# A change to a kernel

A Trainium2 kernel in raw Bass. Each change is traced through the code before it is run; then its result is given, and at the end why.

## The kernel

This version passes the check below. Parts that the changes do not touch are left out, as marked.

~~~python
import concourse.bass as bass
from concourse import mybir
from contextlib import ExitStack
f32 = mybir.dt.float32
bf16 = mybir.dt.bfloat16
i32 = mybir.dt.int32
ACT = mybir.ActivationFunctionType
ALU = mybir.AluOpType
AX = mybir.AxisListType
B, NPATCH, S, D = 32, 64, 65, 256
T = B * S
KC = D // 128
GS = 4
GT = GS * S
NG = B // GS
FT = 416
# ... lines 17 to 19 left out
INNER = HEADS * DH
# ... lines 21 to 23 left out
LN_EPS = 1e-5
# ... lines 25 to 46 left out
        at = 4 + 2 * (t % 2)
# ... lines 48 to 50 left out
    scale, eps = (1.0 + LN_EPS, k.EPS[:, 7:8]) if twice else (1.0, k.EPS[:, 0:1])
    k.norms += 1
    with ExitStack() as st:
        def sb(name, shape):
            return st.enter_context(nc.sbuf_tensor(f"{name}_{k.norms}", shape, f32))
# ... lines 56 to 166 left out
        G = GS * NPATCH
# ... lines 168 to 235 left out
    p, kind, j = phase_tile(n)
    g, h = p // 2, p % 2
    at = kind * INNER + h * 512 + j * 128
    for c in range(KC):
        mm = nc.tensor.matmul(bank[:, 0:GT], k.WQKV[:, c, at:at + 128], k.XN[:, c, g * GT:(g + 1) * GT],
                              start=(c == 0), stop=(c == KC - 1))
    return mm
def attention_fixed_point(nc, k):
# ... lines 244 to 249 left out
    with ExitStack() as st:
        def sb(name, shape, dt=f32):
            return st.enter_context(nc.sbuf_tensor(name, shape, dt))
# ... lines 253 to 381 left out
        def _(act):
            def split(n):
                act.wait_ge(k.filled, n + 1)
                if is_value(n):
                    p, i = n // PAIRS, n % PAIRS - 4
                    if n >= 3:
                        act.wait_ge(k.rounded, queries_before(n - 2))
                        act.wait_ge(k.v_rounded, values_before(n - 2))
                    nc.scalar.activation(C[:, n % 3], lin[n % 2][:, :, 0:GT], ACT.Relu, bias=minus_half).then_inc(k.relued, 1)
                    if values_before(n):
                        act.wait_ge(k.moved, n if i else n - 4)
                    nc.scalar.activation(VN[:, :, :], lin[n % 2][:, :, 0:GT], ACT.Relu, bias=minus_half,
                                         scale=-1.0).then_inc(k.v_split, 1)
                else:
                    if queries_before(n) >= 2:
                        act.wait_ge(k.moved, n - 1)
                    nc.scalar.activation(SG[:, queries_before(n) % 2], lin[n % 2][:, :, 0:GT], ACT.Sign).then_inc(k.signed, 1)
            for v in SLOTS:
# ... lines 400 to 429 left out
                if unit(v - 3):
# ... lines 431 to 434 left out
                    nc.scalar.activation(by_row(PT[:, u % 2]), ST[0:S, :, 0:GT], ACT.Identity,
                                         bias=minus_magic[0:S]).then_inc(k.copied, 1)
                for n in todo[1:]:
                    split(n)
                if projection_of(v):
# ... lines 440 to 447 left out
                    nc.scalar.activation(ZN[:, i % 2], misc[:, 0:GT], ACT.Relu, bias=ZB[:, 1, m:m + 1],
                                         scale=-1.0).then_inc(k.biased, 1)
        @block.gpsimd
        def _(pool):
            def high(dst, ap):
# ... lines 453 to 477 left out
        def _(dve):
# ... lines 479 to 490 left out
            def low(n):
# ... lines 492 to 556 left out
def ffn_piecewise(nc, k, stores):
    NH = 8
    PP = NH // 2
# ... lines 560 to 563 left out
    with ExitStack() as st:
        def sb(name, shape):
            return st.enter_context(nc.sbuf_tensor(name, shape, f32))
        X = sb("f0_moved", [128, 2, 2, FT])
# ... lines 568 to 573 left out
        HID = sb("f0_hidden", [128, 2 * PP, 2, FT])
        OQ = sb("f0_out", [128, KC, FT])
# ... lines 576 to 608 left out
        def _(act):
            def evict(n):
# ... lines 611 to 613 left out
                for r in range(2):
                    m = 2 * (n % PP) + r
                    done = nc.scalar.activation(X[:, n % 2, r], k.ps[2 * (n % 2) + r][:, 0:FT], ACT.Identity, bias=k.F0B[:, m:m + 1])
# ... lines 617 to 627 left out
        def _(dve):
# ... lines 629 to 653 left out
            def output(t):
                h = k.H[:, :, t * FT:(t + 1) * FT]
                dve.wait_ge(k.projected, t + 1)
                for m in range(KC):
                    done = nc.vector.tensor_scalar(OQ[:, m, :], k.ps[4 + 2 * (t % 2) + m][:, 0:FT], k.F0B[:, NH + m:NH + m + 1],
# ... lines 659 to 671 left out
def attention_softmax(nc, k):
# ... lines 673 to 676 left out
    with ExitStack() as st:
        def sb(name, shape, dt=f32):
            return st.enter_context(nc.sbuf_tensor(name, shape, dt))
# ... lines 680 to 700 left out
        def _(pe):
# ... lines 702 to 705 left out
            def scores(v):
# ... lines 707 to 711 left out
                for j in range(4):
                    for r in range(2):
                        rows = slice(r * 64, r * 64 + 64)
# ... lines 715 to 759 left out
            turned = projections = 0
# ... lines 761 to 781 left out
        def _(act):
            def evict(n):
                p, kind, j = phase_tile(n)
# ... lines 785 to 854 left out
def gated_slots(nc, k, E, WG, bias, store):
# ... lines 856 to 859 left out
    NH = 8
# ... lines 861 to 863 left out
    with ExitStack() as st:
        def sb(name, shape, dt=f32):
            return st.enter_context(nc.sbuf_tensor(name, shape, dt))
        LE = sb("logits_expert_major", [128, 2, GT])
        L = sb("logits", [S, B, E])
        KEY = sb("gate_key", [S, B, E])
# ... lines 870 to 873 left out
        KM = sb("gate_keymax", [S, B])
# ... lines 875 to 877 left out
        ROW = sb("slot_row", [128, S])
# ... lines 879 to 881 left out
        HID = sb("f2_hidden", [128, NH, T])
# ... lines 883 to 892 left out
        def _(pe):
# ... lines 894 to 924 left out
            for h in range(2):
                for c in range(KC):
                    for q in range(4):
                        at = (B // 4 * q + GS * h) * S
# ... lines 929 to 971 left out
        def _(dve):
            chain = [0]
            def link(ins):
                chain[0] += 1
                ins.then_inc(k.moved, 1)
                dve.wait_ge(k.moved, chain[0])
# ... lines 978 to 1037 left out
            nc.vector.tensor_tensor(L[:, :, :], L[:, :, :], DEN[:, :].unsqueeze(1).to_broadcast([S, B, E]),
                                    ALU.mult).then_inc(k.routed, 1)
# ... lines 1040 to 1044 left out
            for n in range(N):
                t, m = n // NH, n % NH
                dve.wait_ge(k.bonded, n + 1)
                nc.vector.tensor_tensor(HID[:, m, cols[t]], HID[:, m, cols[t]], spread[n % 4][:, 0:FT], ALU.mult).then_inc(k.hidden, 1)
# ... lines 1049 to 1054 left out
        def _(sp):
            rows = store.rearrange("b e s -> (b e) s")
            back = SEL[:, :].rearrange("p (b s) -> p b s", s=S)
            each = B // NR
            for j in range(NR):
                sp.wait_ge(k.gated, j + 1)
                sp.dma_start(rows[j * 128:(j + 1) * 128, :], WT[:, j, :]).then_inc(k.stored, 16)
                sp.wait_ge(k.stored, stored + 16 * (j + 1))
                sp.dma_start(back[:, j * each:(j + 1) * each], store[j * each:(j + 1) * each].rearrange("b e s -> e b s")).then_inc(k.selected, 16)
    nc.all_engine_barrier(sems_to_clear=k.step_sems)
NE = 8
CH = 128
NCH = (T + CH - 1) // CH
TILE = 256
SLOT_ROUND = 1.5 * 2.0 ** 23
def sorted_tiles(K):
    return (K * T - NE) // TILE + NE
def experts_sorted(nc, k, kind, K, WG, bias, weights, WIDTH, NF1):
    PAIR = kind == "swiglu"
    NT = sorted_tiles(K)
    VB = 2 if PAIR else 1
    k.mixtures += 1
# ... lines 1077 to 1082 stand in the diff
        M = [sb(f"route_max{i}", [CH, NCH]) for i in range(2)]
        KM = sb("route_keymax", [CH, NCH])
        IND = sb("route_indicator", [CH, NCH, NE])
# ... lines 1086 to 1124 stand in the diff
                    mm = nc.tensor.transpose(k.ps[2 + c % 4][0:n, x * 128:(x + 1) * 128], k.XN[:, x, at:at + n], k.IDENT[:, :])
                mm.then_inc(k.transposed, 1)
            pe.wait_ge(k.routed, 1)
            nc.tensor.matmul(k.ps[0][:, 0:NCH * NE], k.ROUTE[:, 0:128], flat(IND[:, :, :]), start=True, stop=False)
# ... lines 1129 to 1140 stand in the diff
                                                 XS[:, j % 3, a, x * 128:(x + 1) * 128], k.IDENT[:, :])
                mm.then_inc(k.turned, 1)
            def first(j, q):
                w = W[j % 3]
                n = j * NF1 + q
                if n >= 4:
                    pe.wait_ge(k.hidden, n - 3)
                else:
                    pe.wait_ge(k.evicted, NCH)
# ... lines 1150 to 1156 left out
            def second(j):
                w = W[j % 3]
                pe.wait_ge(k.hidden, (j + 1) * NF1)
                if j >= 2:
                    pe.wait_ge(k.out_moved, j - 1)
                else:
                    pe.wait_ge(k.indexed, 2)
# ... lines 1164 to 1179 left out
            for c, (at, n) in enumerate(tokens_of):
                pe.wait_ge(k.combined, c + 1)
                if c >= 2:
                    pe.wait_ge(k.added, c - 1)
                for x in range(KC):
                    mm = nc.tensor.transpose(k.ps[2 + c % 2][:, x * CH:x * CH + n], CB[0:n, c % 2, x * 128:(x + 1) * 128],
                                             k.IDENT[0:n, 0:n])
                mm.then_inc(k.weighted, 1)
        @block.scalar
        def _(act):
            def evict(c):
# ... lines 1191 to 1196 stand in the diff
                    act.wait_ge(k.centred, 1)
                    if PAIR:
                        nc.scalar.activation(M[1][:, :], M[1][:, :], ACT.Exp).then_inc(k.exped, 1)
                    else:
                        nc.scalar.activation(L[:, :, :], L[:, :, :], ACT.Exp).then_inc(k.exped, 1)
            for j in range(NT):
                act.wait_ge(k.turned, j + 1)
                if j >= 2:
                    act.wait_ge(k.summed, (j - 1) * NF1)
                nc.scalar.activation(XG[:, j % 2].rearrange("p x t -> p (x t)"), k.ps[0][:, 0:KC * TILE],
                                     ACT.Copy).then_inc(k.lifted, 1)
                for q in range(NF1):
                    n = j * NF1 + q
                    act.wait_ge(k.summed, n + 1)
                    if PAIR:
                        if n >= 2:
                            act.wait_ge(k.hidden, n - 1)
                        nc.scalar.activation(SU[:, n % 2], tile_banks(j, q)[:, 0:TILE], ACT.Silu).then_inc(k.signed, 1)
                    else:
                        if j >= 2 and q == 0:
                            act.wait_ge(k.projected, j - 1)
                        b = OB + q
# ... lines 1219 to 1228 stand in the diff
            chain = [0]
            def link(ins):
                chain[0] += 1
                ins.then_inc(k.moved, 1)
                dve.wait_ge(k.moved, chain[0])
            def per_expert(m):
                return m.unsqueeze(2).to_broadcast([CH, NCH, NE])
            def per_chunk(e):
                return e.unsqueeze(1).to_broadcast([CH, NCH, NE])
# ... lines 1238 to 1258 stand in the diff
                link(nc.vector.scalar_tensor_tensor(L[:, :, :], O[0][:, :, :], NEG, L[:, :, :], ALU.mult, ALU.add))
                first_max(O[1][:, :, :], L[:, :, :], M[1][:, :])
                link(nc.vector.tensor_tensor(IND[:, :, :], O[0][:, :, :], O[1][:, :, :], ALU.add))
                nc.vector.tensor_tensor(M[1][:, :], M[1][:, :], M[0][:, :], ALU.subtract).then_inc(k.centred, 1)
                link(nc.vector.tensor_tensor(IND[:, :, :], IND[:, :, :], per_expert(k.ROUTE[:, 128:128 + NCH]), ALU.mult))
            else:
                link(nc.vector.reduce_max(M[0][:, :], L[:, :, :], AX.X))
                nc.vector.tensor_tensor(L[:, :, :], L[:, :, :], per_expert(M[0][:, :]), ALU.subtract).then_inc(k.centred, 1)
# ... lines 1267 to 1280 left out
            nc.vector.tensor_copy(KM[:, 0:1], SCAN[:, 1, 16, 0:1]).then_inc(k.routed, 1)
            if PAIR:
# ... lines 1283 to 1285 left out
                link(nc.vector.tensor_tensor(M[1][:, :], M[1][:, :], M[0][:, :], ALU.mult))
            dve.wait_ge(k.spread, 2)
            link(nc.vector.tensor_scalar(TN[:, 0], k.ps[1][:, 0:NE], 1.0 / TILE, 0.5 - 0.5 / TILE, ALU.mult, ALU.add))
            link(nc.vector.tensor_scalar(TN[:, 0], TN[:, 0], SLOT_ROUND, -SLOT_ROUND, ALU.add, ALU.add))
            earlier = k.ROUTE[:, 145:209].rearrange("p (e f) -> p e f", f=NE)
# ... lines 1291 to 1313 stand in the diff
                else:
                    b2 = W[j % 3][:, OB + NF1:OB + NF1 + D]
                    nc.vector.tensor_tensor(YT[:, j % 3], k.ps[6 + j % 2][:, 0:2 * D].rearrange("p (a d) -> p a d", d=D),
                                            b2.unsqueeze(1).to_broadcast([CH, 2, D]), ALU.add).then_inc(k.out_moved, 1)
            for j in range(NT):
                if PAIR:
                    for q in range(NF1):
# ... lines 1321 to 1324 left out
                        nc.vector.tensor_tensor(HID[:, j % 2, q, :], SU[:, n % 2], tile_banks(j, q)[:, TILE:2 * TILE],
                                                ALU.mult).then_inc(k.hidden, 1)
# ... lines 1327 to 1329 left out
                    move(j - 1)
            move(NT - 1)
# ... lines 1332 to 1338 stand in the diff
                nc.vector.tensor_tensor(h, h, k.ps[2 + c % 2][:, 0:KC * CH].rearrange("p (x t) -> p x t", t=CH)[:, :, 0:n],
# ... lines 1340 to 1367 stand in the diff
                    if not PAIR:
# ... lines 1369 to 1383 stand in the diff
    PAD = S + LAGS - 1
    SLOTS = 12
    QUADS = LAGS // 4
# ... lines 1387 to 1389 left out
    with ExitStack() as st:
        def sb(name, shape, dt=f32):
            return st.enter_context(nc.sbuf_tensor(name, shape, dt))
# ... lines 1393 to 1406 left out
        def rows(ap, m):
            return ap[:, m * GS:(m + 1) * GS, :]
# ... lines 1409 to 1412 left out
        def whole(ap, x):
            return ap[:, x % 2].rearrange("p (m b) s -> p m (b s)", m=KC)
        def done(x, i):
# ... lines 1416 to 1420 left out
        def _(pe):
            def disp(x):
# ... lines 1423 to 1428 left out
                mm.then_inc(k.filled, 1)
            def turn(x):
                pe.wait_ge(k.evicted, done(x, 0))
# ... lines 1432 to 1471 left out
            def quad(g, j):
                half, i = j // 4, j % 4
                at = (3 - i) * 8
# ... lines 1475 to 1604 left out
        def _(dve):
            def combine(g, half):
# ... lines 1607 to 1611 left out
                nc.vector.scalar_tensor_tensor(lg, SIG[:, :, :], -5.0, banks(4 * half), ALU.mult, ALU.add).then_inc(k.combined, 1)
            def centre(g, s):
# ... lines 1614 to 1617 left out
                nc.vector.reduce_max(top, got.rearrange("p m j h -> p m h j"), AX.X).then_inc(k.maxed, 1)
# ... lines 1619 to 1621 left out
                nc.vector.tensor_tensor(WS[:, s], got,
                                        top.unsqueeze(2).to_broadcast([S, KC, LAGS, 8]), ALU.subtract).then_inc(k.shifted, 1)
# ... lines 1624 to 1636 left out
            nc.vector.tensor_scalar(HB[:, 0:1], k.A2B[:, 5:6], 0.5, None, ALU.mult).then_inc(k.offset, 1)
# ... lines 1638 to 1640 left out
            for g in range(NG):
                dve.wait_ge(k.evicted, done(g, 5))
                for n, lag in enumerate(LAG):
                    w = S - lag
                    at = QUADS * g + n // 4
                    slot = (LAGS * g + n) % SLOTS
                    if at >= 3:
                        dve.wait_ge(k.bonded, at - 2)
                    nc.vector.scalar_tensor_tensor(U[:, slot, 0, :, 0:w], ASs[:, g % 2, :, 0:w], k.POS[:, lag:lag + 1],
                                                   BSs[:, g % 2, :, lag:S], ALU.add, ALU.add).then_inc(k.added, 1)
                    if n == 0:
                        dve.wait_ge(k.evicted, done(g, 6))
                    if n not in ON_POOL:
                        nc.vector.tensor_tensor(U[:, slot, 1, :, 0:w], ADs[:, g % 2, :, 0:w], BDs[:, g % 2, :, lag:S],
                                                ALU.add).then_inc(k.gated, 1)
                    if g:
                        if n == 8:
# ... lines 1658 to 1664 stand in the diff
            combine(NG - 1, 1)
            for s in range(GS):
                centre(NG - 1, s)
# ... lines 1668 to 1674 stand in the diff
                    sp.dma_start(skewed[g * GS + s].rearrange("(m t c) -> t m c", m=KC, c=(PAD + 1) * 8)[:, :, 0:LAGS * 8],
                                 WS[:, s].rearrange("p m j h -> p m (j h)")).then_inc(k.loaded, 16)
            sp.wait_ge(k.loaded, 16 * GS * NG)
# ... lines 1678 to 1681 left out
        mm = nc.tensor.matmul(out[r:r + 32, :], V32[:, s, 8 * c + h, :], PT[:, h * S:(h + 1) * S],
                              start=(h % 2 == 0), stop=(h % 2 == 1))
    return mm
def windows_out(nc, k, skewed):
# ... lines 1686 to 1688 left out
    with ExitStack() as st:
        def sb(name, shape, dt=f32):
            return st.enter_context(nc.sbuf_tensor(name, shape, dt))
        V32 = sb("wo_v", [S, RING, HEADS, 32])
        WD = sb("wo_weights", [S, RING, KC, S * 8])
        WH = sb("wo_weights_by_head", [S, 2, KC, 8, S])
# ... lines 1695 to 1716 left out
        def _(pe):
            def values(b):
# ... lines 1719 to 1723 left out
                mm.then_inc(k.filled, 1)
# ... lines 1725 to 1780 left out
        def _(dve):
            def pairs(ap):
                return ap.rearrange("p (a e w) -> p a e w", e=2, w=DH3)
            def normalise(b):
# ... lines 1785 to 1789 left out
                for m in range(KC):
                    done = nc.vector.tensor_tensor(WH[:, b % 2, m], wd[:, m], total[:, m].unsqueeze(2).to_broadcast([S, 8, S]), ALU.mult)
                done.then_inc(k.multiplied, 1)
            dve.wait_ge(k.padded, 1)
            for v in SLOTS:
                b = v // 2 + 1
                if v % 2 == 0 and b < B:
# ... lines 1797 to 1800 left out
                    for e in range(2):
                        done = nc.vector.tensor_tensor(v32[:, :, e, DH3 * e:DH3 * e + DH3], pairs(val[0:S, 0:D])[:, :, e, :],
# ... lines 1803 to 1839 left out
def attention_narrow(nc, k):
    W = 2 * GT
    SLOTS = range(-GS, UNITS + 13)
    with ExitStack() as st:
        def sb(name, shape, dt=f32):
            return st.enter_context(nc.sbuf_tensor(name, shape, dt))
# ... lines 1846 to 1874 left out
        def _(pe):
            def product(n):
                kind, what = products[n]
# ... lines 1878 to 1887 left out
                elif kind == "v":
                    g, c = what // 2, what % 2
                    for s in range(GS):
                        at = g * GT + s * S
# ... lines 1892 to 1948 left out
        def _(act):
            n = 0
            for v in SLOTS:
# ... lines 1952 to 1962 left out
                for kind, what in products_of(v):
                    n += 1
                    if kind in "qk":
# ... lines 1966 to 1969 left out
                        nc.scalar.activation(QK[:, what % 2, i, :], lin[:, 0:GT], ACT.Identity,
                                             bias=k.A3B[:, 2 * i + c:2 * i + c + 1]).then_inc(k.evicted, 1)
# ... lines 1972 to 1997 left out
        def _(dve):
# ... lines 1999 to 2002 left out
            for v in SLOTS:
# ... lines 2004 to 2011 left out
                if unit(v - 1):
# ... lines 2013 to 2016 left out
                    nc.vector.reduce_sum(SUM[:, u % 2], by_head(SM[:, u % 4]), AX.X).then_inc(k.rowsum, 1)
                if unit(v):
                    dve.wait_ge(k.masked, v + 1)
                    nc.vector.reduce_max(MX[:, v % 2], by_head(SM[:, v % 4]), AX.X).then_inc(k.maxed, 1)
# ... lines 2021 to 2023 left out
                if unit(v):
                    dve.wait_ge(k.maxed, v + 1)
                    nc.vector.tensor_tensor(by_head(SM[:, v % 4]), by_head(SM[:, v % 4]),
                                            MX[:, v % 2].unsqueeze(2).to_broadcast([S, 8, S]), ALU.subtract).then_inc(k.centred, 1)
                for kind, what in products_of(v):
                    n += 1
                    if kind == "v":
                        c = what % 2
                        dve.wait_ge(k.filled, n)
# ... lines 2033 to 2035 left out
                        bias = k.A3VB[:, c * 128:(c + 1) * 128].rearrange("p (a e w) -> p a e w", e=2, w=DH3)
# ... lines 2037 to 2040 left out
                    if kind == "o":
                        g, m = what
                        h = k.H[:, m, g * GT:(g + 1) * GT]
                        dve.wait_ge(k.filled, n)
# ... lines 2045 to 2052 left out
STEP_SEMS = ("filled evicted summed centred squared varied rooted inverted normed shifted xg "
             "moved rounded scored exped probs out_moved weighted out_done projected signed clipped "
             "score_signed score_moved score_done out_signed score_clipped multiplied prob_moved "
             "out_clipped biased added floored gelu0 gelu1 subtracted quantised offset masked maxed "
# ... lines 2057 to 2063 stand in the diff
        k = Ctx()
        k.d = d
        k.mixtures = k.stores = k.first_loads = 0
        k.norms = 0
        def sb(name, shape, dt=f32):
            return ctx.enter_context(nc.sbuf_tensor(name, shape, dt))
        def sem(name):
            return ctx.enter_context(nc.semaphore(name))
        k.H = sb("residual", [128, KC, T])
        k.XN = sb("normed_x", [128, KC, T])
# ... lines 2074 to 2089 left out
        k.IDENT = sb("identity", [128, 128])
        k.MASK = sb("causal_mask", [S, S])
        k.small_loads = [(k.A0B[:, :], d["attn0_b"]), (k.F0B[:, :], d["ffn0_b"]), (k.A1LN[:, :], d["attn1_ln"]),
# ... lines 2093 to 2099 stand in the diff
        k.TRI = sb("earlier_in_block", [128, k.TB * k.TB])
        k.EX, k.EXB = k.WA[0:16, 6144:7168], sb("expert_rows_bf16", [16, 1024], bf16)
        A2 = {"disp": [128, KC, D], "val": [128, KC, D], "proj": [128, KC, D]}
        A2.update({n: [128, 128] for n in ("strain", "nstrain", "wj", "wi", "wdam", "state")})
        k.A2W = {n: sb(f"attn2_{n}", shape)[tuple(slice(None) for _ in shape)] for n, shape in A2.items()}
# ... lines 2105 to 2112 left out
        k.ZEROS = k.WB[0:S, 4096:4096 + (S + LAGS) * HEADS]
# ... lines 2114 to 2130 left out
        k.ps = [k.PS[:, i] for i in range(8)]
        (k.filled, k.evicted, k.summed, k.centred, k.squared, k.varied, k.rooted, k.inverted,
         k.normed, k.shifted, k.xg, k.moved, k.rounded, k.scored, k.exped, k.probs, k.out_moved, k.weighted,
         k.out_done, k.projected, k.signed, k.clipped, k.score_signed, k.score_moved, k.score_done,
         k.out_signed, k.score_clipped, k.multiplied, k.prob_moved, k.out_clipped, k.biased, k.added,
         k.floored, k.gelu0, k.gelu1, k.subtracted, k.quantised, k.offset, k.masked, k.maxed, k.rowsum,
         k.transposed, k.copied, k.gated, k.hidden, k.loaded, k.prefetched, k.padded, k.bonded,
# ... lines 2138 to 2149 stand in the diff
        k.attn_loaded = [(k.attn_w, 32), (k.attn_w, 64)]
        k.ffn0_w = sem("ffn0_weights_loaded")
        k.ffn0_loaded = (k.ffn0_w, 32)
        k.gate_w, k.a2_w, k.a2f_w, k.a3_w = (sem(n) for n in ("router_loaded", "attn2_loaded", "ffn2_loaded", "attn3_loaded"))
        k.zeroed, k.first_expert, k.selected = sem("zeroed"), sem("first_expert_loaded"), sem("selected")
        k.expert_w = [k.expert_w0, k.expert_w1, k.expert_w2]
# ... lines 2156 to 2164 stand in the diff
                sp.dma_start(dst, d[n]).then_inc(k.gate_w, 16)
        def load_attn1(sp):
            load_attn(sp, 1)
            for dst, n in k.a2_list:
                sp.dma_start(dst, d[n]).then_inc(k.a2_w, 16)
        def zero_stores(sp):
# ... lines 2171 to 2178 stand in the diff
            sp.dma_start(k.F2W2, d["f2w2"].rearrange("k p n -> p k n")).then_inc(k.a2f_w, 16)
            sp.dma_start(k.A3W, d["a3w"].rearrange("k p n -> p k n")).then_inc(k.a3_w, 16)
# ... lines 2181 to 2189 left out
        layernorm(nc, k, k.H, k.XN, loads=load_tables)
        attention_fixed_point(nc, k)
        layernorm(nc, k, k.H, k.XN, loads=load_attn1)
        ffn_piecewise(nc, k, zero_stores)
        layernorm(nc, k, k.H, k.XN, k.A1LN, twice=True)
        attention_softmax(nc, k)
        layernorm(nc, k, k.H, k.XN, loads=load_late)
# ... lines 2197 to 2210 left out
def laid_out(x):
    import numpy as np
    def chunks(w):
# ... lines 2214 to 2240 left out
    def every(b):
        return np.tile(b, 128 // b.size)
    def rows(b, n=S):
        return np.ascontiguousarray(np.broadcast_to(b, (n, b.size)))
    f = np.float32
    for i, w in ((1, x["L1_ffn_Wg"]), (2, x["L2_ffn_wg"]), (3, x["L3_ffn_Wg"])):
        a[f"wg{i}"] = inner(np.pad(w, ((0, 0), (0, 32 - w.shape[1]))))
    a["bg2"], a["bg3"] = rows(x["L2_ffn_bg"]), rows(x["L3_ffn_bg"], 128)
# ... lines 2249 to 2256 stand in the diff
    tb = np.arange(TRI_BLOCK)
    a["tri"] = rows((tb[None, :] < tb[:, None]).reshape(-1), 128).astype(f)
# ... lines 2259 to 2306 left out
~~~

## The check

Each version is built for the chip and then run in the instruction-level simulator with its race detector on. The run must end, and the outputs must be finite and agree with the reference within bounds. A version can fail by a data race, a semaphore race, a deadlock, NaN or inf, wrong values, a read of memory that it has not written, or a refusal by the build. The simulator fills memory that was never written with NaN and refuses most reads of bytes that still belong to an earlier tile.

## Change 1, to the kernel above

~~~diff
--- before.py
+++ after.py
@@ -1077,6 +1077,12 @@
     with ExitStack() as st:
         def sb(name, shape, dt=f32):
             return st.enter_context(nc.sbuf_tensor(f"{name}_{k.mixtures}", shape, dt))
+        BIG = sb("moe_shared", [CH, K * NCH * D])
+        LE = BIG[:, 0:512]
+        LOW = BIG[:, 0:K * NCH * CH].rearrange("p (n q) -> p n q", q=CH)
+        HIGH, IDS = (BIG[:, K * NCH * (CH + v * 2 * NT):K * NCH * (CH + (v + 1) * 2 * NT)].rearrange("p (n h) -> p n h", h=2 * NT)
+                     for v in range(2))
+        G = BIG[:, :].rearrange("p (c i d) -> p c i d", i=K, d=D)
         L = sb("route_logits", [CH, NCH, NE])
         KEY = sb("route_key", [CH, NCH, NE])
         O = [sb(f"route_choice{i}", [CH, NCH, NE]) for i in range(2)]
@@ -1086,39 +1092,49 @@
         SCAN = sb("route_scan", [CH, 2, 16 + NCH, NE])
         SLOT = sb("route_slot", [CH, NCH, NE])
         PF = sb("route_rows", [CH, K, NCH])
-        ROW = sb("route_rows_int", [CH, K, NCH], i32)
+        HL = sb("route_rows_split", [CH, 2, K, NCH])
+        MAPF = sb("slot_map", [CH, 3, 2 * NT])
+        MAP = sb("slot_map_int", [CH, 2, 2 * NT], i32)
         TN = sb("route_tiles", [CH, 2, NE])
         CMP = sb("route_done", [CH, NT, NE])
         TLF = sb("route_list", [CH, NT])
         TL = sb("route_list_int", [CH, NT], i32)
-        XT = sb("token_rows", [CH, NCH, D])
-        XS = sb("tile_rows", [CH, 3, 2, D])
-        XG = sb("tile_x", [128, 2, KC, TILE])
+        WORK = sb("tile_buffers", [128, 12 * D + 2 * TILE * (KC + NF1)])
+        XT = WORK[:, 0:NCH * D].rearrange("p (c d) -> p c d", d=D)
+        XS = WORK[:, 0:6 * D].rearrange("p (r a d) -> p r a d", a=2, d=D)
+        YT = WORK[:, 6 * D:12 * D].rearrange("p (r a d) -> p r a d", a=2, d=D)
+        XG = WORK[:, 12 * D:12 * D + 2 * KC * TILE].rearrange("p (r x t) -> p r x t", x=KC, t=TILE)
+        HID = WORK[:, 12 * D + 2 * KC * TILE:].rearrange("p (r q t) -> p r q t", q=NF1, t=TILE)
         SU = sb("tile_act", [128, 2, TILE])
-        HID = sb("tile_hidden", [128, 2, NF1, TILE])
-        YT = sb("tile_out", [CH, 3, 2, D])
-        G = sb("token_gathered", [CH, 4, K, D])
         CB = sb("token_combined", [CH, 2, D])
         W3RD = sb("weights_third", [128, WIDTH])
         W = [k.WB[:, 0:WIDTH], k.WB[:, WIDTH:2 * WIDTH], W3RD[:, :]]
         O2 = KC * NF1 * 128 * VB
         OB = O2 + NF1 * D
         tokens_of = [(c * CH, min(CH, T - c * CH)) for c in range(NCH)]
-        sent, gathered = k.rows_sent, list(k.rows_gathered)
-        k.rows_sent += 16 * K * NCH
-        k.rows_gathered = [n + 16 * K * len(range(r, NCH, 4)) for r, n in enumerate(gathered)]
+        splits = [range(i * K * NCH // 4, (i + 1) * K * NCH // 4) for i in range(4)]
+        groups = [range(c, min(c + 4, NCH)) for c in range(0, NCH, 4)]
         block = st.enter_context(nc.Block())
         def tile_banks(j, q):
             return k.ps[2 + (j * NF1 + q) % 4]
         @block.tensor
         def _(pe):
             pe.wait_ge(k.gate_w, 16 * k.gate_loads)
-            for c, (at, n) in enumerate(tokens_of):
-                for x in range(KC):
-                    mm = nc.tensor.matmul(k.ps[7][0:n, c * NE:(c + 1) * NE], k.XN[:, x, at:at + n], WG[:, x, 0:NE],
+            for x in range(KC):
+                for q in range(4):
+                    mm = nc.tensor.matmul(k.ps[6][32 * q:32 * q + 32, 0:512], WG[:, x, :], k.XN[:, x, 512 * q:512 * q + 512],
                                           start=(x == 0), stop=(x == KC - 1))
             mm.then_inc(k.filled, 1)
+            at, n = tokens_of[-1]
+            for x in range(KC):
+                nc.tensor.matmul(k.ps[1][0:n, 0:NE], k.XN[:, x, at:at + n], WG[:, x, 0:NE],
+                                 start=(x == 0), stop=(x == KC - 1))
             for c, (at, n) in enumerate(tokens_of):
+                if c == 4:
+                    pe.wait_ge(k.biased, 1)
+                    for i in range(4):
+                        mm = nc.tensor.transpose(k.ps[7][:, i * 128:(i + 1) * 128], LE[:, i * 128:(i + 1) * 128], k.IDENT[:, :])
+                    mm.then_inc(k.filled, 1)
                 if c >= 4:
                     pe.wait_ge(k.evicted, c - 3)
                 for x in range(KC):
@@ -1129,12 +1145,18 @@
             nc.tensor.matmul(k.ps[0][:, 0:NCH * NE], k.ONES[:, :], flat(SCAN[:, 1, 16:16 + NCH, :]),
                              start=False, stop=True).then_inc(k.spread, 1)
             nc.tensor.matmul(k.ps[1][:, 0:NE], k.ONES[:, :], SCAN[:, 1, 15 + NCH, :], start=True, stop=True).then_inc(k.spread, 1)
+            for i, part in enumerate(splits):
+                pe.wait_ge(k.marked, i + 1)
+                for r in part:
+                    n = tokens_of[r % NCH][1]
+                    mm = nc.tensor.matmul(k.ps[7][:, 0:2 * NT], LOW[0:n, r, :], IDS[0:n, r, :], start=(r == 0), stop=(r == K * NCH - 1))
+            mm.then_inc(k.inverse, 1)
             def turn(j):
-                pe.wait_ge(k.row_tile[j % 3], 16 * (j // 3 + 1))
+                pe.wait_ge(k.row_tile[j % 3], 32 * (j // 3 + 1))
                 if j >= 1:
                     pe.wait_ge(k.lifted, j)
                 else:
-                    pe.wait_ge(k.indexed, 1)
+                    pe.wait_ge(k.indexed, 2)
                 for a in range(2):
                     for x in range(KC):
                         mm = nc.tensor.transpose(k.ps[0][:, x * TILE + a * 128:x * TILE + (a + 1) * 128],
@@ -1191,6 +1213,8 @@
                 n = tokens_of[c][1]
                 act.wait_ge(k.transposed, c + 1)
                 nc.scalar.activation(XT[0:n, c, :], k.ps[2 + c % 4][0:n, 0:D], ACT.Copy).then_inc(k.evicted, 1)
+            act.wait_ge(k.filled, 1)
+            nc.scalar.activation(LE, k.ps[6][:, :], ACT.Copy).then_inc(k.biased, 1)
             for c in range(NCH):
                 evict(c)
                 if c == 7:
@@ -1219,10 +1243,10 @@
                         nc.scalar.activation(HID[:, j % 2, q, :], tile_banks(j, q)[:, 0:TILE], ACT.Gelu,
                                              bias=W[j % 3][:, b:b + 1]).then_inc(k.hidden, 1)
             for c, (at, n) in enumerate(tokens_of):
-                act.wait_ge(k.gathered[c % 4], gathered[c % 4] + 16 * K * (c // 4 + 1))
+                act.wait_ge(k.returned[c // 4], 16 * K)
                 if c >= 2:
                     act.wait_ge(k.weighted, c - 1)
-                done = nc.scalar.activation(CB[0:n, c % 2], G[0:n, c % 4, 0], ACT.Copy, scale=M[0][0:n, c:c + 1])
+                done = nc.scalar.activation(CB[0:n, c % 2], G[0:n, c, 0], ACT.Copy, scale=M[0][0:n, c:c + 1])
                 done.then_inc(k.multiplied if PAIR else k.combined, 1)
         @block.vector
         def _(dve):
@@ -1238,21 +1262,24 @@
             def first_max(onehot, v, m):
                 link(nc.vector.reduce_max(m, v, AX.X))
                 link(nc.vector.tensor_tensor(KEY[:, :, :], v, per_expert(m), ALU.is_equal))
-                link(nc.vector.tensor_tensor(KEY[:, :, :], KEY[:, :, :], per_chunk(k.ROUTE[:, 233:241]), ALU.mult))
+                link(nc.vector.tensor_tensor(KEY[:, :, :], KEY[:, :, :], per_chunk(k.ROUTE[:, 337:345]), ALU.mult))
                 link(nc.vector.reduce_max(KM[:, :], KEY[:, :, :], AX.X))
                 link(nc.vector.tensor_tensor(onehot, KEY[:, :, :], per_expert(KM[:, :]), ALU.is_equal))
             link(nc.vector.memset(L[:, :, :], 0.0))
             link(nc.vector.memset(SCAN[:, :, 0:16, :], 0.0))
             last = NCH - 1
             n = tokens_of[last][1]
-            dve.wait_ge(k.filled, 1)
-            whole = k.ps[7][:, 0:last * NE].rearrange("p (c e) -> p c e", e=NE)
-            part = k.ps[7][0:n, last * NE:NCH * NE].rearrange("p (c e) -> p c e", e=NE)
+            dve.wait_ge(k.filled, 2)
+            whole = k.ps[7][:, :].rearrange("p (j q e) -> p q j e", q=4, e=32)[:, :, :, 0:NE]
+            part = k.ps[1][0:n, 0:NE].unsqueeze(1)
+            most = L[:, 0:last, :].rearrange("p (q j) e -> p q j e", q=4)
             if bias is None:
-                link(nc.vector.tensor_copy(L[:, 0:last, :], whole))
+                nc.vector.tensor_copy(most, whole).then_inc(k.moved, 1)
+                chain[0] += 1
                 link(nc.vector.tensor_copy(L[0:n, last:NCH, :], part))
             else:
-                link(nc.vector.tensor_tensor(L[:, 0:last, :], whole, bias.unsqueeze(1).to_broadcast([CH, last, NE]), ALU.add))
+                nc.vector.tensor_tensor(most, whole, bias.unsqueeze(1).unsqueeze(1).to_broadcast([CH, 4, 4, NE]), ALU.add).then_inc(k.moved, 1)
+                chain[0] += 1
                 link(nc.vector.tensor_tensor(L[0:n, last:NCH, :], part, bias[0:n].unsqueeze(1), ALU.add))
             if PAIR:
                 first_max(O[0][:, :, :], L[:, :, :], M[0][:, :])
@@ -1291,23 +1318,49 @@
             link(nc.vector.tensor_tensor(CMP[:, 0:NE, :], TN[:, 0].unsqueeze(1).to_broadcast([CH, NE, NE]), earlier, ALU.mult))
             link(nc.vector.reduce_sum(TN[:, 1], CMP[:, 0:NE, :], AX.X))
             link(nc.vector.tensor_tensor(TN[:, 0], TN[:, 0], TN[:, 1], ALU.add))
+            every = k.ROUTE[:, 209:209 + NT]
+            link(nc.vector.tensor_tensor(CMP[:, :, :], TN[:, 0].unsqueeze(1).to_broadcast([CH, NT, NE]),
+                                         every.unsqueeze(2).to_broadcast([CH, NT, NE]), ALU.is_le))
+            link(nc.vector.reduce_sum(TLF[:, :], CMP[:, :, :], AX.X))
+            link(nc.vector.tensor_scalar(TLF[:, :], TLF[:, :], float(NE - 1), None, ALU.min))
+            nc.vector.tensor_copy(TL[:, :], TLF[:, :]).then_inc(k.indexed, 1)
             link(nc.vector.tensor_scalar(TN[:, 1], TN[:, 1], float(TILE), None, ALU.mult))
             link(nc.vector.tensor_tensor(SLOT[:, :, :], k.ps[0][:, 0:NCH * NE].rearrange("p (c e) -> p c e", e=NE),
                                          per_chunk(TN[:, 1]), ALU.add))
             for i in range(K):
                 link(nc.vector.tensor_tensor(O[i][:, :, :], O[i][:, :, :], SLOT[:, :, :], ALU.mult))
                 link(nc.vector.reduce_sum(PF[:, i, :], O[i][:, :, :], AX.X))
-            nc.vector.tensor_copy(ROW[:, :, :], PF[:, :, :]).then_inc(k.indexed, 1)
-            every = k.ROUTE[:, 209:209 + NT]
-            link(nc.vector.tensor_tensor(CMP[:, :, :], TN[:, 0].unsqueeze(1).to_broadcast([CH, NT, NE]),
-                                         every.unsqueeze(2).to_broadcast([CH, NT, NE]), ALU.is_le))
-            link(nc.vector.reduce_sum(TLF[:, :], CMP[:, :, :], AX.X))
-            link(nc.vector.tensor_scalar(TLF[:, :], TLF[:, :], float(NE - 1), None, ALU.min))
-            nc.vector.tensor_copy(TL[:, :], TLF[:, :]).then_inc(k.indexed, 1)
+            link(nc.vector.tensor_scalar(HL[:, 0], PF[:, :, :], 1.0 / CH, 0.5 / CH - 0.5, ALU.mult, ALU.add))
+            link(nc.vector.tensor_scalar(HL[:, 0], HL[:, 0], SLOT_ROUND, -SLOT_ROUND, ALU.add, ALU.add))
+            link(nc.vector.scalar_tensor_tensor(HL[:, 1], HL[:, 0], -float(CH), PF[:, :, :], ALU.mult, ALU.add))
+            high, low = (HL[:, v].rearrange("p i c -> p (i c)") for v in range(2))
+            for part in splits:
+                some, n = slice(part[0], part[-1] + 1), len(part)
+                link(nc.vector.tensor_tensor(HIGH[:, some], k.ROUTE[:, 209:209 + 2 * NT].unsqueeze(1).to_broadcast([CH, n, 2 * NT]),
+                                             high[:, some].unsqueeze(2).to_broadcast([CH, n, 2 * NT]), ALU.is_equal))
+                nc.vector.tensor_tensor(LOW[:, some], k.ROUTE[:, 209:209 + CH].unsqueeze(1).to_broadcast([CH, n, CH]),
+                                        low[:, some].unsqueeze(2).to_broadcast([CH, n, CH]), ALU.is_equal).then_inc(k.moved, 1)
+                chain[0] += 1
+                ids = k.ROUTE[:, 345 + part[0]:345 + part[0] + n]
+                link(nc.vector.tensor_tensor(IDS[:, some], HIGH[:, some], ids.unsqueeze(2).to_broadcast([CH, n, 2 * NT]), ALU.mult))
+                nc.vector.tensor_copy(KM[:, 0:1], IDS[:, part[0], 0:1]).then_inc(k.marked, 1)
+            dve.wait_ge(k.inverse, 1)
+            link(nc.vector.tensor_copy(MAPF[:, 2], k.ps[7][:, 0:2 * NT]))
+            if PAIR:
+                link(nc.vector.tensor_scalar(MAPF[:, 0], MAPF[:, 2], T + 0.5, -float(T), ALU.is_gt, ALU.mult))
+                link(nc.vector.scalar_tensor_tensor(MAPF[:, 0], MAPF[:, 0], -1.0, MAPF[:, 2], ALU.add, ALU.add))
+            else:
+                link(nc.vector.tensor_scalar(MAPF[:, 0], MAPF[:, 2], -1.0, None, ALU.add))
+            link(nc.vector.tensor_scalar(MAPF[:, 0], MAPF[:, 0], 0.0, None, ALU.max))
+            nc.vector.tensor_copy(MAP[:, 0], MAPF[:, 0]).then_inc(k.indexed, 1)
+            link(nc.vector.tensor_scalar(MAPF[:, 1], MAPF[:, 2], 0.0, None, ALU.is_equal))
+            link(nc.vector.tensor_tensor(MAPF[:, 1], MAPF[:, 1], k.ROUTE[:, 379:379 + 2 * NT], ALU.mult))
+            link(nc.vector.scalar_tensor_tensor(MAPF[:, 1], MAPF[:, 1], -1.0, MAPF[:, 2], ALU.add, ALU.add))
+            nc.vector.tensor_copy(MAP[:, 1], MAPF[:, 1]).then_inc(k.indexed, 1)
             def move(j):
                 dve.wait_ge(k.projected, j + 1)
                 if j >= 3:
-                    dve.wait_ge(k.row_out[j % 3], 16 * (j // 3))
+                    dve.wait_ge(k.row_out[j % 3], 32 * (j // 3))
                 y = YT[:, j % 3].rearrange("p a d -> p (a d)")
                 if PAIR:
                     nc.vector.tensor_copy(y, k.ps[6 + j % 2][:, 0:2 * D]).then_inc(k.out_moved, 1)
@@ -1332,7 +1385,7 @@
             for c, (at, n) in enumerate(tokens_of):
                 if PAIR:
                     dve.wait_ge(k.multiplied, c + 1)
-                    nc.vector.scalar_tensor_tensor(CB[0:n, c % 2], G[0:n, c % 4, 1], M[1][0:n, c:c + 1], CB[0:n, c % 2],
+                    nc.vector.scalar_tensor_tensor(CB[0:n, c % 2], G[0:n, c, 1], M[1][0:n, c:c + 1], CB[0:n, c % 2],
                                                    ALU.mult, ALU.add).then_inc(k.combined, 1)
                 dve.wait_ge(k.weighted, c + 1)
                 h = k.H[:, :, at:at + n]
@@ -1340,28 +1393,36 @@
                                         ALU.add).then_inc(k.added, 1)
         @block.gpsimd
         def _(pool):
-            pool.wait_ge(k.zeroed, 16 * (NG + 1))
-            pool.wait_ge(k.indexed, 1)
-            for c, (at, n) in enumerate(tokens_of):
-                pool.wait_ge(k.evicted, c + 1)
-                for i in range(K):
-                    nc.gpsimd.indirect_dma_start(k.SENT, bass.IndirectOffsetOnAxis(ROW[0:n, i, c:c + 1], 0),
-                                                 XT[0:n, c, :], None).then_inc(k.sent, 16)
-            for r in range(3):
-                pool.wait_ge(k.row_out[r], 16 * len(range(r, NT, 3)))
-            for c, (at, n) in enumerate(tokens_of):
-                if c >= 4:
-                    pool.wait_ge(k.combined, c - 3)
-                for i in range(K):
-                    nc.gpsimd.indirect_dma_start(G[0:n, c % 4, i, :], None, k.MADE[0:NT * TILE, :],
-                                                 bass.IndirectOffsetOnAxis(ROW[0:n, i, c:c + 1], 0)).then_inc(k.gathered[c % 4], 16)
+            def fetch(j):
+                if j >= 3:
+                    pool.wait_ge(k.turned, j - 2)
+                for a in range(2):
+                    nc.gpsimd.indirect_dma_start(XS[:, j % 3, a, :], None, k.ROWS[:, :],
+                                                 bass.IndirectOffsetOnAxis(MAP[:, 0, 2 * j + a:2 * j + a + 1], 0)).then_inc(k.row_tile[j % 3], 16)
+            def send(j):
+                pool.wait_ge(k.out_moved, j + 1)
+                for a in range(2):
+                    nc.gpsimd.indirect_dma_start(k.MADE, bass.IndirectOffsetOnAxis(MAP[:, 1, 2 * j + a:2 * j + a + 1], 0),
+                                                 YT[:, j % 3, a, :], None).then_inc(k.row_out[j % 3], 16)
+            pool.wait_ge(k.rows_kept, 16 * len(groups))
+            pool.wait_ge(k.indexed, 2)
+            for j in range(3):
+                fetch(j)
+            pool.wait_ge(k.indexed, 3)
+            for j in range(NT):
+                send(j)
+                if j + 3 < NT:
+                    fetch(j + 3)
         @block.sync
         def _(sp):
-            def store(j):
-                sp.wait_ge(k.out_moved, j + 1)
-                sp.dma_start(k.MADE[j * TILE:(j + 1) * TILE, :].rearrange("(a p) d -> p a d", p=CH), YT[:, j % 3]).then_inc(k.row_out[j % 3], 16)
-            sp.wait_ge(k.zeroed, 16 * (NG + 1))
-            sp.wait_ge(k.indexed, 2)
+            for chunks in groups:
+                sp.wait_ge(k.evicted, chunks[-1] + 1)
+                at, n = tokens_of[chunks[0]]
+                many = len(chunks)
+                sp.dma_start(k.ROWS[at:at + many * n, :].rearrange("(c p) d -> p c d", p=n),
+                             XT[0:n, chunks[0]:chunks[0] + many, :]).then_inc(k.rows_kept, 16)
+            sp.wait_ge(k.zeroed, 16 * NG)
+            sp.wait_ge(k.indexed, 1)
             for j in range(NT):
                 if j >= 3:
                     sp.wait_ge(k.projected, j - 2)
@@ -1369,15 +1430,14 @@
                         sp.wait_ge(k.out_moved, j - 2)
                 e = sp.value_load(TL[0:1, j:j + 1], min_val=0, max_val=NE - 1)
                 sp.dma_start(W[j % 3], weights[bass.ds(e, 1)].rearrange("a p n -> p (a n)")).then_inc(k.expert_w[j % 3], 16)
-                if j == 0:
-                    sp.wait_ge(k.sent, sent + 16 * K * NCH)
-                if j >= 3:
-                    sp.wait_ge(k.turned, j - 2)
-                sp.dma_start(XS[:, j % 3], k.SENT[j * TILE:(j + 1) * TILE, :].rearrange("(a p) d -> p a d", p=CH)).then_inc(k.row_tile[j % 3], 16)
-                if j >= 3:
-                    store(j - 3)
-            for j in range(NT - 3, NT):
-                store(j)
+            for r in range(3):
+                sp.wait_ge(k.row_out[r], 32 * len(range(r, NT, 3)))
+            for g, chunks in enumerate(groups):
+                at, n = tokens_of[chunks[0]]
+                many = len(chunks)
+                for i in range(K):
+                    sp.dma_start(G[0:n, chunks[0]:chunks[0] + many, i, :],
+                                 k.MADE[i * T + at:i * T + at + many * n, :].rearrange("(c p) d -> p c d", p=n)).then_inc(k.returned[g], 16)
     nc.all_engine_barrier(sems_to_clear=k.step_sems)
 def windows(nc, k, skewed):
     R = GS * KC
@@ -1658,7 +1718,7 @@
                             combine(g - 1, 1)
                         if n in (13, 14, 17, 18):
                             centre(g - 1, (13, 14, 17, 18).index(n))
-                        if n == 25:
+                        if n == 30:
                             normaliser(g - 1)
                     if n == 27:
                         combine(g, 0)
@@ -1668,7 +1728,7 @@
             normaliser(NG - 1)
         @block.sync
         def _(sp):
-            sp.wait_ge(k.zeroed, 16 * (NG + 1))
+            sp.wait_ge(k.zeroed, 16 * NG)
             for g in range(NG):
                 sp.wait_ge(k.exped, g + 1)
                 for s in range(GS):
@@ -2057,7 +2117,8 @@
              "rowsum transposed copied gated hidden loaded prefetched padded bonded "
              "spread values arrived0 arrived1 arrived2 arrived3 routed combined indexed turned lifted "
              "expert_w0 expert_w1 expert_w2 row_tile0 row_tile1 row_tile2 row_out0 row_out1 row_out2 "
-             "v_rounded v_split relued proj_moved proj_clipped").split()
+             "v_rounded v_split relued proj_moved proj_clipped marked inverse rows_kept "
+             "returned0 returned1 returned2 returned3 returned4").split()
 def tower(nc, d, out):
     ctx = ExitStack()
     with ctx:
@@ -2093,7 +2154,7 @@
                          (k.A1B[:, :], d["attn1_b"]), (k.IDENT[:, :], d["ident"]), (k.MASK[:, :], d["mask"])]
         k.WG1, k.WG2, k.WG3 = (sb(f"router_{i}", [128, KC, 32]) for i in (1, 2, 3))
         k.BG2, k.BG3 = sb("router_bias_2", [S, 16]), sb("router_bias_3", [128, 8])
-        k.ROUTE = sb("route_tables", [128, 241])
+        k.ROUTE = sb("route_tables", [128, 427])
         k.RANKS = sb("expert_ranks", [S, 16])
         k.LATER = sb("later_positions", [128, S])
         k.TB = TRI_BLOCK
@@ -2138,12 +2199,11 @@
          k.spread, k.values, k.arrived0, k.arrived1, k.arrived2, k.arrived3, k.routed,
          k.combined, k.indexed, k.turned, k.lifted, k.expert_w0, k.expert_w1, k.expert_w2,
          k.row_tile0, k.row_tile1, k.row_tile2, k.row_out0, k.row_out1, k.row_out2,
-         k.v_rounded, k.v_split, k.relued, k.proj_moved, k.proj_clipped) = steps_own = [sem(n) for n in STEP_SEMS]
+         k.v_rounded, k.v_split, k.relued, k.proj_moved, k.proj_clipped, k.marked, k.inverse, k.rows_kept,
+         k.returned0, k.returned1, k.returned2, k.returned3, k.returned4) = steps_own = [sem(n) for n in STEP_SEMS]
         nums = [h.num for h in steps_own]
         assert sorted(nums) == list(range(min(nums), max(nums) + 1))
         k.step_sems = range(min(nums), max(nums) + 1)
-        k.sent, k.gathered = sem("rows_sent"), [sem(f"rows_gathered_{r}") for r in range(4)]
-        k.rows_sent, k.rows_gathered = 0, [0] * 4
         k.patch = [sem(f"patches_{g}") for g in range(NG)]
         k.tok_w, k.small, k.consts, k.stored = sem("tok_weights"), sem("small_loaded"), sem("constants"), sem("stored")
         k.attn_w = sem("attn_weights_loaded")
@@ -2156,9 +2216,10 @@
         k.row_tile = [k.row_tile0, k.row_tile1, k.row_tile2]
         k.row_out = [k.row_out0, k.row_out1, k.row_out2]
         k.arrived = [k.arrived0, k.arrived1, k.arrived2, k.arrived3]
+        k.returned = [k.returned0, k.returned1, k.returned2, k.returned3, k.returned4]
         gate2 = nc.dram_tensor("gates_2", (B, 16, S), f32, kind="Internal").ap()
-        k.SENT = nc.dram_tensor("expert_rows_in", (sorted_tiles(2) * TILE, D), f32, kind="Internal").ap()
-        k.MADE = nc.dram_tensor("expert_rows_out", (sorted_tiles(2) * TILE, D), f32, kind="Internal").ap()
+        k.ROWS = nc.dram_tensor("normed_rows", (T, D), f32, kind="Internal").ap()
+        k.MADE = nc.dram_tensor("expert_rows", (2 * T + sorted_tiles(2) * TILE, D), f32, kind="Internal").ap()
         skewed = nc.dram_tensor("skewed_weights", (B, S * (S + LAGS) * HEADS), f32, kind="Internal").ap()
         def load_tables(sp):
             for dst, n in k.gate_list:
@@ -2171,8 +2232,6 @@
             for b in range(0, B, GS):
                 sp.dma_start(skewed[b:b + GS].rearrange("b (t c) -> t b c", c=(S + LAGS) * HEADS),
                              k.ZEROS[:, :].unsqueeze(1).to_broadcast([S, GS, (S + LAGS) * HEADS])).then_inc(k.zeroed, 16)
-            sp.dma_start(k.SENT.rearrange("(p r) d -> p (r d)", p=64).rearrange("p (r c) -> p r c", c=6 * D),
-                         k.ZEROS[0:64, 0:6 * D].unsqueeze(1).to_broadcast([64, sorted_tiles(2) * TILE // 64 // 6, 6 * D])).then_inc(k.zeroed, 16)
         def load_late(sp):
             sp.dma_start(k.F2W1, d["f2w1"].rearrange("k p n -> p k n")).then_inc(k.a2f_w, 16)
             sp.dma_start(k.EX, d["ex"]).then_inc(k.a2f_w, 16)
@@ -2249,8 +2308,11 @@
     up_to = np.where(np.arange(128)[:, None] < np.arange(128)[None, :], f(0), f(-1))
     held = (np.arange(NCH)[None, :] * CH + np.arange(128)[:, None] < T).astype(f)
     before = (np.arange(NE)[None, :] < np.arange(NE)[:, None]).astype(f).reshape(-1)
-    a["route"] = np.concatenate([up_to, held, rows(before, 128), rows(np.arange(24), 128),
-                                 rows(16 - np.arange(NE), 128)], axis=1).astype(f)
+    row = np.arange(2)[None, :, None] * T + np.arange(NCH)[None, None, :] * CH + np.arange(128)[:, None, None] + 1
+    row = (row * held[:, None, :]).reshape(128, -1)
+    spare = 2 * T + 1 + np.arange(2 * sorted_tiles(2))[None, :] * CH + np.arange(128)[:, None]
+    a["route"] = np.concatenate([up_to, held, rows(before, 128), rows(np.arange(128), 128),
+                                 rows(16 - np.arange(NE), 128), row, spare], axis=1).astype(f)
     a["ranks"] = rows(16 - np.arange(16)).astype(f)
     a["later"] = rows(S - 1 - np.arange(S), 128).astype(f)
     a["ex"] = (np.arange(16)[:, None] == np.arange(1024)[None, :] // 64).astype(f)
~~~

### Trace

1. Hunks in order.
- Buffers: `BIG` carries views `LE`, `LOW`, `HIGH`, `IDS`, `G`. `WORK` carries `XT`, `XS`, `YT`, `XG`, `HID`. `ROW` gives way to `HL`, `MAPF`, `MAP`. `splits` and `groups` are added.
- PE: router product into ps[6] by quadrants, last chunk into ps[1], transposes of `LE` into ps[7], an inverse-map matmul into ps[7]. `turn` waits 32s and `indexed` 2.
- ACT: copy ps[6] to `LE` (`biased`); the final reads of `G` wait `returned`.
- DVE: logits from ps[7]/ps[1], tile list first (`indexed` 1), split rows, one-hots (`marked`), maps (`indexed` 2, 3), `row_out` 32s.
- Pool: `fetch` and `send`. SP: `ROWS` stores, weights, `G` loads.
- windows: `normaliser(g - 1)` moves from n 25 to 30; `zeroed` becomes 16*NG.
- Semaphores: eight step names added, `sent` and `gathered` removed. `ROUTE` grows to 427 columns. DRAM gets `ROWS` and a longer `MADE`; the `SENT` zero store goes.

2. Sizes. T = 2080, NCH = 17, last chunk n = 32. K=2: NT = 4152//256 + 8 = 24. K=1: NT = 8 + 8 = 16. For K=2, `BIG` is 34*256 = 8704 columns: `LOW` 0..4352, `HIGH` 34*128..34*176, `IDS` 34*176..34*224, inside 8704. For K=1: 17*128, 17*160, 17*192, inside 17*256. In `WORK`, `XT` takes 0..4352, `XS` 0..1536, `YT` 1536..3072, `XG` 3072..4096, `HID` from 4096. With NF1 at least 1 the end is at least 4608, so `XT` fits.

3. Is there space? For K=2 the old set `XT, XS, XG, YT, G` held 17408+6144+4096+6144+8192 = 41984 bytes plus `HID`. The new set is 34816+16384 = 51200 plus the same `HID`, and about 2 KiB of small tables. Growth is about 11 KiB. WIDTH and the persistent tiles are left out, so no total can be formed. This stays a residual risk.

4. Router product. `k.ps[6][32 * q:32 * q + 32, 0:512]` has x outer and q inner, with start at x == 0. Does the start of q=1 clear q=0's bits? The Trainium skill's PSUM page makes the zero region bank × written quadrants, so each q clears only its own. 512 fp32 columns fill one bank exactly. Lhs columns are 32, matching `k.WG1` [128, KC, 32], padded with zeros by `np.pad`.

5. Layout. `LE[32q+e, t]` is the logit of token 512q+t. Transpose i puts it at ps[7][p, 128i+32q+e], token 512q+128i+p, chunk 4q+i. `"p (j q e) -> p q j e"` against `"p (q j) e -> p q j e"` agrees. Three free dims is a legal pattern, and each instruction has one PSUM input. The bias broadcast [CH,4,4,8] matches.

6. Who orders this? ACT waits `filled` 1, copies, increments `biased`. PE reaches c == 4 after the transposes of four chunks, waits `biased`, and sends `filled` to 2. ACT's `evict(7)` with the `centred` wait needs only PE c=7, which needs `evicted` 4; DVE needs only `filled` 2. There is no cycle. The ps[1] matmul has no increment, but the tensor engine page says matmuls complete in program order, so `filled` 2 covers it. ps[1] is rewritten only after `routed`, past the DVE read.

7. DVE instructions without a link: `most` is written, then `part` is linked with chain counting both. They write disjoint chunks 0..15 and 16; the next reader follows `wait_ge(k.moved, chain)`. Both come after the linked memset of `L`.

8. Tables. `up_to` 128, `held` 17 → 145, `before` 64 → 209, arange(128) → 337, ranks → 345, `row` 34 → 379, `spare` 48 → 427. Uses `337:345`, `345 + part[0]` and `379:379 + 2 * NT` match.

9. Row split. PF/128 + 1/256 - 0.5, rounded: remainder 0 gives -0.496, remainder 127 gives +0.496, so it is the floor. HL1 = PF - 128*high. Splits for K=2 are 0..8, 8..17, 17..25, 25..34; for K=1 0..4, 4..8, 8..12, 12..17. None is empty. Index r = i*NCH + c agrees between `high`, the `row` reshape and `tokens_of[r % NCH]`.

10. One-hots. `HIGH` is linked; `LOW` increments `moved`; `IDS` is linked, so its wait covers `LOW`; then the KM copy increments `marked`. PE at `marked` i+1 finds all three ready. `LOW` overwrites `LE`, whose PE reads ended before `filled` 2. Repeated writes of KM[:, 0:1] have linked DVE instructions between them, and DVE is strict FIFO, so a later `moved` count stands after the earlier copy.

11. Inverse matmul: out [128, 2*NT], partition low, column high; one start at r=0 and one stop at the end. ps[7] had already been read by DVE before `marked`. Each filled slot gets one id, each empty slot 0. For K=2, ids 1..2080 and 2081..4160; threshold 2080.5 gives the token as id-1 or id-2081, and empties clamp to 0. MAP1 is id-1, or spare-1 = 4160 + h*128 + p, at most 4160+6143 = 10303; `MADE` has 4160+6144 = 10304 rows. All scatter rows are unique, as the DMA page demands.

12. Does unzeroed DRAM get read? `ROWS`: groups 0-3, 4-7, 8-11, 12-15, 16 write 2048+32 = 2080 rows; pool waits 16*5. `MADE` rows i*T+tok are each scattered, since every token has a slot for each i. The `SENT` zeroing is no longer needed.

13. Aliases. `XS` over `XT`: pool waits `rows_kept` 80 before `fetch(0)`. `XG`, `HID`, `YT` all follow `turned`, which follows `row_tile`, which follows that fetch. `G` over `LOW`/`IDS`: SP waits every `row_out`, behind `indexed` 3, behind `inverse`.

14. `indexed` now counts TL 1, MAP0 2, MAP1 3. SP reads TL at 1. `turn(0)` at 2 lies after SLOT's read of ps[0]. `second(0)` and `second(1)` at 2 lie after MAPF's read of ps[7]; ps[6] was read before `biased`. Pool's first send waits 3.

15. Loops. `fetch(3)` waits `turned` 1 and uses slot 0; `fetch(12)` waits `turned` 10, so tile 9 of slot 0 is done. PE waits 32*(j//3+1), full counts, with the next fetch into that slot behind the turn. `move(12)` waits `row_out[0]` 128 = four sends of two. Last for K=2: 8 tiles per slot, 256. Pool does `send(j)` before `fetch(j + 3)`, so turn(j+3) needs second(j). The PE driver loop is left out; it would have to turn three tiles ahead to cycle, and only a three-slot `XS` exists.

16. Return. Five semaphores each receive 16*K, c//4 ends at 4. Each wait is for the full total, so partial DMA counts cannot satisfy it. All are in STEP_SEMS in the same order as the tuple, and all are awaited before the barrier clear.

17. `zeroed`: `zero_stores` now issues B/GS = 8 = NG DMAs; both printed waits use 16*NG, before WB is overwritten.

18. windows: `half, i = j // 4` with two halves gives 32 lags, so n == 30 is reached. `normaliser(g - 1)` now follows `combine(g, 0)` at 27. Could ACT's work for (g,0) wait on the normaliser? The bodies are left out. `centre(g, ...)`, which overwrites WS, first comes in the next trip at 13, so the printed order on WS holds.

19. Weighing. No printed line yields a fault. The riskiest new access is pool's `fetch(0)` writing `XS` over `XT`; `pool.wait_ge(k.rows_kept, 16 * len(groups))` closes it. Residual risks are the SBUF total and the moved normaliser. The forecast is a pass.

Verdict before the run: it passes the check (chance of passing: 83 in 100).

### Result

The version failed with a semaphore race.

~~~text
SemaphoreRace: Pool (I-29227) drains, which waits for semaphore $164 row_tile1 to reach 416, the software DGE's count for the DMAs it queued on it, but the semaphore is at 160 after being decremented or cleared without a dma_reset: on hardware Pool is still waiting (dma_reset the semaphore before clearing it).
~~~

## Trying a fix

Pool drains and expects 416 on `row_tile1`, the software DGE's own count; the semaphore holds 160. Slot 1 gets 8 tiles when NT is 24 and 5 when NT is 16, each with two gathers of 16: 256 + 160 = 416. Between the two mixtures `nc.all_engine_barrier(sems_to_clear=k.step_sems)` zeroed it, while the software count stayed. The change set this off by moving the `row_tile` and `row_out` DMAs from sync to Pool's `indirect_dma_start` in `fetch` and `send`, leaving both in `STEP_SEMS`. `row_out` has the same slip. All six need to stay uncleared, with waits on running totals, as the removed `k.sent` and `k.gathered` had. A reset before the clear would also serve, but no printed line shows its form. `returned` and `rows_kept` are sync DMAs and can stay.

~~~diff
--- before.py
+++ after.py
@@ -1115,4 +1115,6 @@
         splits = [range(i * K * NCH // 4, (i + 1) * K * NCH // 4) for i in range(4)]
         groups = [range(c, min(c + 4, NCH)) for c in range(0, NCH, 4)]
+        passed = list(k.rows_passed)
+        k.rows_passed = [n + 32 * len(range(r, NT, 3)) for r, n in enumerate(passed)]
         block = st.enter_context(nc.Block())
         def tile_banks(j, q):
@@ -1153,5 +1155,5 @@
             mm.then_inc(k.inverse, 1)
             def turn(j):
-                pe.wait_ge(k.row_tile[j % 3], 32 * (j // 3 + 1))
+                pe.wait_ge(k.row_tile[j % 3], passed[j % 3] + 32 * (j // 3 + 1))
                 if j >= 1:
                     pe.wait_ge(k.lifted, j)
@@ -1361,5 +1363,5 @@
                 dve.wait_ge(k.projected, j + 1)
                 if j >= 3:
-                    dve.wait_ge(k.row_out[j % 3], 32 * (j // 3))
+                    dve.wait_ge(k.row_out[j % 3], passed[j % 3] + 32 * (j // 3))
                 y = YT[:, j % 3].rearrange("p a d -> p (a d)")
                 if PAIR:
@@ -1432,5 +1434,5 @@
                 sp.dma_start(W[j % 3], weights[bass.ds(e, 1)].rearrange("a p n -> p (a n)")).then_inc(k.expert_w[j % 3], 16)
             for r in range(3):
-                sp.wait_ge(k.row_out[r], 32 * len(range(r, NT, 3)))
+                sp.wait_ge(k.row_out[r], passed[r] + 32 * len(range(r, NT, 3)))
             for g, chunks in enumerate(groups):
                 at, n = tokens_of[chunks[0]]
@@ -2117,5 +2119,5 @@
              "rowsum transposed copied gated hidden loaded prefetched padded bonded "
              "spread values arrived0 arrived1 arrived2 arrived3 routed combined indexed turned lifted "
-             "expert_w0 expert_w1 expert_w2 row_tile0 row_tile1 row_tile2 row_out0 row_out1 row_out2 "
+             "expert_w0 expert_w1 expert_w2 "
              "v_rounded v_split relued proj_moved proj_clipped marked inverse rows_kept "
              "returned0 returned1 returned2 returned3 returned4").split()
@@ -2199,5 +2201,4 @@
          k.spread, k.values, k.arrived0, k.arrived1, k.arrived2, k.arrived3, k.routed,
          k.combined, k.indexed, k.turned, k.lifted, k.expert_w0, k.expert_w1, k.expert_w2,
-         k.row_tile0, k.row_tile1, k.row_tile2, k.row_out0, k.row_out1, k.row_out2,
          k.v_rounded, k.v_split, k.relued, k.proj_moved, k.proj_clipped, k.marked, k.inverse, k.rows_kept,
          k.returned0, k.returned1, k.returned2, k.returned3, k.returned4) = steps_own = [sem(n) for n in STEP_SEMS]
@@ -2214,6 +2215,7 @@
         k.zeroed, k.first_expert, k.selected = sem("zeroed"), sem("first_expert_loaded"), sem("selected")
         k.expert_w = [k.expert_w0, k.expert_w1, k.expert_w2]
-        k.row_tile = [k.row_tile0, k.row_tile1, k.row_tile2]
-        k.row_out = [k.row_out0, k.row_out1, k.row_out2]
+        k.row_tile = [sem(f"row_tile{r}") for r in range(3)]
+        k.row_out = [sem(f"row_out{r}") for r in range(3)]
+        k.rows_passed = [0] * 3
         k.arrived = [k.arrived0, k.arrived1, k.arrived2, k.arrived3]
         k.returned = [k.returned0, k.returned1, k.returned2, k.returned3, k.returned4]
~~~

The six semaphores leave the cleared range, so Pool's count and the value should both reach 416 on `row_tile1`. `passed` carries 32 per tile of each slot into the second mixture, and every printed wait on the six adds it. The semaphore total is unchanged, and the names and tuple of the step semaphores shrink alike. A left-out use of `k.row_tile0` or a second fault behind this one remains possible, wrong values included; both look less likely than a pass. Chance of passing: 88 in 100.

The patched version passed the check.

The run confirms that the six semaphores can leave the cleared range and that the adjusted waits still end with right outputs; the patched version was not run on a chip. The patch cures the fault: value and DGE count now run on together. It gives up no overlap and no part of the change, and no other printed place needs the same mending. No run tested the `row_out` half alone, so its need is not proven.

## Why change 1 failed

The deciding rule comes from the message: a semaphore that the software DGE counts must not be cleared without a `dma_reset` if Pool queues more DMAs on it afterwards. The Trainium skill's page "DMA: Bandwidth & Descriptors" asks for a dedicated semaphore that is 0 at first DMA use. Before the change, sync issued the DMAs on `row_tile` and `row_out`. By the message a chip would leave Pool waiting, which is a hang (not run).

The trace in hindsight. Step 16 holds for the `returned` semaphores, whose DMAs SP issues: they are in `STEP_SEMS` and are awaited before the clear. For DMAs that Pool issues on the same semaphore in both mixtures, an awaited total is not enough, and no step asked which engine issues each cleared DMA. So the sentence of step 19, "No printed line yields a fault", is false: the clear of `row_tile` between the mixtures is printed. Step 15 counted `row_out[0]` to 256 within one call and did not carry the count into the next.

The printed diff held the clue. The old Pool DMAs used `k.sent` and `k.gathered`, made outside the step list, with running bases `k.rows_sent` and `k.rows_gathered`. The old `row_tile` and `row_out` were incremented by `sp.dma_start`. Step 1 listed the removal of `sent` and `gathered` without asking what they protected. The patched version brings such a base back as `k.rows_passed`.

Step 17 is also loose: it puts both printed waits on `zeroed` before `WB` is overwritten, but only the one in `experts_sorted` guards weight loads into `WB`; the one in `windows` comes before the `skewed` stores. Step 15 inferred the unseen tensor-engine loop from the three-slot `XS`, which does not prove it.

To carry over. When a change moves DMAs from sync to Pool, check whether their completion semaphores are in a list that a barrier clears between calls. If they are, either keep those semaphores out of the clear and wait on running totals, as the old Pool DMAs here did, or do a `dma_reset` before the clear, as the message asks.
